# A change to a kernel

A Trainium2 kernel in raw Bass. Each change is traced through the code before it is run; then its result is given, and at the end why.

## The kernel

This version passes the check below. Parts that the changes do not touch are left out, as marked.

~~~python
import concourse.bass as bass
from concourse import mybir
from contextlib import ExitStack
def vit_tower(nc, x0, x1, x2, w0t, w1t, w2t, b012, wft, bf, idx0, idx1, idx2, w_qkv, w_out, b_out, ln_g, ln_b,
              wrt, ew1, eb1, ew2, eb2, c_ident, c_tri, c_interp1, c_interp2, c_iota, out):
    fp32, bf16, i32 = mybir.dt.float32, mybir.dt.bfloat16, mybir.dt.int32
    ALU, ACT, AX = mybir.AluOpType, mybir.ActivationFunctionType, mybir.AxisListType
    ds = bass.ds
    P = 128
    B, T, E = out.shape
    TT = T // P
    NT = B * TT
    GP = 16
    C0, C1, C2 = (a.shape[1] // B for a in (x0, x1, x2))
    T1, T2 = idx1.shape[0] // GP, idx2.shape[0] // GP
    EM = w0t.shape[1]
    KH = E // 2
    HD, HEADS = 16, E // 16
# ... lines 19 to 24 stand in the diff
    KM = KS + NPART
    X0, X1, X2 = GP * C0, GP * C1, GP * C2
    QC = 2 * E // P
    STAGE = (slice(0, 2), slice(2, QC))
    RUNS = {0: ((0, 0, P), (1, 0, E - P), (1, E - P, P)), 1: ((2, 0, P),)}
    NX1, NX2 = X1 // KH, X2 // P
    G1, B2 = GP // NX1, P // T2
    assert X0 + T2 + T1 == P
    NE, _, FF = ew1.shape
    FC = FF // P
# ... lines 35 to 45 left out
    KR, HC = E - P, FC // 2
    w1c_d = nc.dram_tensor("up_rest", (NE, P, FF // 2), fp32).ap()
# ... lines 48 to 51 left out
    with ctx:
        def sb(name, shape, dt=fp32):
            return ctx.enter_context(nc.sbuf_tensor(name, shape, dt))
# ... lines 55 to 82 left out
        lng_b = sb("lng_b", [P, E])
        lnb_b = sb("lnb_b", [P, E])
# ... lines 85 to 87 left out
        n_shared, n_pixels = 17800, 5840
        shared = sb("shared", [P, n_shared])
        pixels = sb("pixels", [P, n_pixels])
        def carve(memory, size):
# ... lines 92 to 113 left out
        g1 = carve(pixels, n_pixels)([T1, GP, B * C1])
        hrow = carve(pixels, n_pixels)([P, B, E])
        xs0 = sb("xs0", [P, TT, GP, C0])
        hr = sb("hr", [P, NT, E])
        st1 = sb("st1", [P, TT, 6])
        mv1 = sb("mv1", [P, TT, 2])
# ... lines 120 to 126 stand in the diff
        qs = [early([KM, HEADS, T], bf16) for p in range(2)]
        ks = [early([KM, HEADS, T], bf16) for p in range(2)]
        v = [sb(f"v{p}", [P, TT, HEADS, 2 * HD]) for p in range(2)]
        negmax = sb("negmax", [P, TT, HEADS])
        nmr = sb("nmr", [P, 2, TT, HH])
        nm = sb("nm", [P, 2, TT, NPART, HH], bf16)
        nmT = sb("nmT", [NPART * HH, 2, T], bf16)
        pT = early([P, HEADS, 2 * T])
# ... lines 135 to 140 stand in the diff
        x1Ts = under_qs([KH, B, NX1, T1])
        w2f = sb("w2f", [P, NX2, E])
        oT = sb("oT", [P, G, T])
        rden = sb("rden", [P, TT, HEADS])
        on = sb("on", [P, TT, HEADS, HD])
        onT = sb("onT", [KH, 2 * T])
        yb = sb("yb", [P, TT, E])
        st2 = sb("st2", [P, TT, 6])
        mv2 = sb("mv2", [P, TT, 2])
        rs2 = sb("rs2", [P, TT])
        var2 = sb("var2", [P, TT])
        yn = sb("yn", [P, TT, E])
        yg = sb("yg", [P, TT, E])
        yl = sb("yl", [P, TT, E])
        st3 = sb("st3", [P, TT, 6])
        mv3 = sb("mv3", [P, TT, 2])
        rs3 = sb("rs3", [P, TT])
        var3 = sb("var3", [P, TT])
        xrow = sb("xrow", [P, NT, E])
        x2T = sb("x2T", [KH, 2 * T])
        lg = sb("lg", [P, NT, NE])
        x2c = sb("x2c", [P, TT, E])
# ... lines 163 to 222 left out
        BK = ps("BK", [P, 8, 512])
        S, ST, M0, M1 = BK[:, 0:HU, :], BK[:, HU:2 * HU, :], BK[:, 6, :], BK[:, 7, :]
        H = [[BK[:, 2 * p + c // HC, c % HC * P:(c % HC + 1) * P] for c in range(FC)] for p in range(2)]
        XT = [BK[:, 4 + p, :] for p in range(2)]
        Y = [BK[:, 6 + p, 0:E] for p in range(2)]
        names = ("ld_const ld_idx0 ld_idx1 ld_idx2 ga0 ga1 ga2 dve_init pool_init ld_pad pool_xs "
                 "pe_xT pe_h pe_x1T pe_q pe_k pe_v pe_s pe_nmT pe_st pe_pv "
# ... lines 230 to 236 stand in the diff
                 "out_done st_w1c ld_b1 pe_b1 dve_b1 r_hot").split()
        s = {n: sem(n) for n in names}
# ... lines 239 to 262 stand in the diff
            if not (isinstance(count, int) and count <= 0):
# ... lines 264 to 270 stand in the diff
                return e, new
            def first(t, e, new):
                w = t % NW
                wait_prev(sp, s["m_s1"], t - NW + 1)
                sp.dma_start(w1a[w][:, :], ew1[ds(e, 1), 0:P, :].rearrange("a k f -> (a k) f"), cond=new) \
# ... lines 276 to 379 left out
        def moe_vector(dve):
            done = [0]
# ... lines 382 to 529 left out
        def _(sp):
# ... lines 531 to 533 left out
            consts = [
# ... lines 535 to 545 left out
                (bout_b[:, :], b_out.partition_broadcast(P)), (lng_b[:, :], ln_g.partition_broadcast(P)),
                (lnb_b[:, :], ln_b.partition_broadcast(P)),
            ]
            for dst, src in consts:
                sp.dma_start(dst, src).then_inc(s["ld_const"], 16)
# ... lines 551 to 565 stand in the diff
                        sp.dma_start(ks[p][at * HD:(at + 1) * HD, :, :],
                                     src[part].rearrange("(d h) t -> d h t", d=HD)).then_inc(s[f"ld_qk{p}"], 16)
                    return
                at = 0
                for nq in range(NPART, 0, -1):
# ... lines 571 to 585 stand in the diff
            sp.dma_start(g1_d.rearrange("(p c) n -> p c n", p=P), g1r[:, :, :]).then_inc(s["st_g1"], 16)
            sp.wait_ge(s["st_g2"], 16)
            sp.wait_ge(s["st_g1"], 16)
            sp.dma_start(g1[:, :, :], g1_d.rearrange("(t g) n -> t g n", g=GP)).then_inc(s["ld_g1"], 16)
            rows = g2_d.rearrange("(t g) (b c) -> b t g c", g=GP, c=C2)
            for b in range(B):
                at = b % B2 * T2
                sp.dma_start(x2r[at:at + T2, b // B2, :].rearrange("t (g c) -> t g c", c=C2), rows[b]) \
                    .then_inc(s["ld_x2"], 16)
            sp.wait_ge(s["act_o2"], 1)
            sp.dma_start(o2_d.rearrange("(k q) e -> q k e", q=P), o2s[:, :, :]).then_inc(s["st_o2"], 16)
# ... lines 597 to 606 stand in the diff
            sp.dma_start(rows[:, :, E:2 * P], xrow[:, :, P:E]).then_inc(s["st_x2"], 16)
            moe_loads(sp)
        @block.tensor
        def _(pe):
# ... lines 611 to 614 left out
            def fold():
# ... lines 616 to 620 left out
                transpose(flat[0:EM, X2 + X1:X2 + X1 + X0], w0s[:, :], X0).then_inc(s["pe_wT"], 1)
                pe.wait_ge(s["act_wT"], 1)
# ... lines 623 to 648 left out
            def level1():
# ... lines 650 to 658 left out
                for b in range(B):
# ... lines 660 to 662 left out
                    if b % 2:
                        last.then_inc(s["pe_o1"], 1)
                pe.wait_ge(s["act_o1"], B // 2)
                pe.wait_ge(s["dve_wf"], 2)
                pe.wait_ge(s["ld_o2"], 16)
            def f_xT(n):
                for c in range(TT):
                    last = transpose(M0[0:X0, c * P:(c + 1) * P], xs0[:, c, :, :].rearrange("p g c -> p (g c)"), P)
                last.then_inc(s["pe_xT"], 1)
            def f_h(n):
                pe.wait_ge(s["act_xT"], n + 1)
                for c in range(TT):
                    last = nc.tensor.matmul(M0[:, c * E:(c + 1) * E], hl[:, c * P:(c + 1) * P],
                                            hrow[:, ds(n, 1), :].rearrange("p a e -> p (a e)"), start=True, stop=True)
                last.then_inc(s["pe_h"], 1)
            def f_x1T(n):
                pe.wait_ge(s["dve_x1"], n + 1)
                for c in range(2):
                    for t in range(TT):
# ... lines 682 to 699 stand in the diff
                if u == 0:
                    pe.wait_ge(s[f"ld_qk{p}"], N_QK * half(i, p) + N_QK)
                wait_prev(pe, s["dve_max"], U * i + u)
                for t in range(TT):
                    for a in range(HU):
# ... lines 705 to 708 left out
            def a_nmT(i, v):
                pe.wait_ge(s["pool_nm"], 2 * i + v + 1)
                for t in range(TT):
                    last = nc.tensor.matmul(M1[0:NPART * HH, t * P:(t + 1) * P],
                                            nm[:, v, t, :, :].rearrange("p a h -> p (a h)"), ident16[:, :],
# ... lines 714 to 722 stand in the diff
                        last = nc.tensor.matmul(ST[:, a, t * T:(t + 1) * T], ks[p][:, h, t * P:(t + 1) * P],
                                                qs[p][:, h, :], start=True, stop=True)
                last.then_inc(s["pe_st"], 1)
# ... lines 726 to 732 stand in the diff
                                                pT[:, GU * g + a, t * T:(t + 1) * T],
                                                start=(t == 0), stop=(t == TT - 1))
                last.then_inc(s["pe_pv"], 1)
# ... lines 736 to 741 stand in the diff
                    last = transpose(M1[:, g * P:(g + 1) * P], oT[:, g, t * P:(t + 1) * P], P)
                last.then_inc(s["pe_oT"], 1)
            def b_onT(j):
                pe.wait_ge(s["dve_on"], TT * j + TT)
# ... lines 746 to 751 left out
            def b_y(j):
                pe.wait_ge(s["act_onT"], j + 1)
# ... lines 754 to 759 left out
            def b_x2T(j):
                pe.wait_ge(s["dve_x2"], j + 1)
                for c in range(2):
                    for t in range(TT):
                        last = transpose(M1[0:KH, (c * TT + t) * P:(c * TT + t + 1) * P],
                                         x2c[:, t, c * KH:(c + 1) * KH], P)
                last.then_inc(s["pe_x2T"], 1)
            def b_lg(j):
# ... lines 768 to 854 stand in the diff
            act.wait_ge(s["ld_const"], n_const)
            def copies():
                act.wait_ge(s["pe_wT"], 1)
                nc.scalar.activation(wT[:, :], BK[0:EM, 0:2, :].rearrange("p b n -> p (b n)")[:, 0:X2 + X1 + X0],
                                     ACT.Copy).then_inc(s["act_wT"], 1)
                act.wait_ge(s["pe_wf"], 1)
                nc.scalar.activation(w2f[:, :, :].rearrange("p (b c) e -> p b c e", c=2),
                                     BK[:, 2:5, 0:2 * E].rearrange("p b (c e) -> p b c e", e=E), ACT.Copy)
                nc.scalar.activation(w1f[:, :, :], BK[0:KH, 5, 0:2 * E].rearrange("p (c e) -> p c e", e=E), ACT.Copy) \
                    .then_inc(s["act_wf"], 1)
                act.wait_ge(s["pe_x2T_"], 1)
                nc.scalar.activation(x2Ts[:, :, :, :].rearrange("p k c t -> p (k c t)"),
                                     BK[:, 0:3, :].rearrange("p b n -> p (b n)"), ACT.Copy).then_inc(s["act_x2T_"], 1)
                act.wait_ge(s["pe_o2"], 1)
                nc.scalar.activation(o2s[:, :, :], BK[:, 7, 0:2 * E].rearrange("p (k e) -> p k e", e=E), ACT.Copy) \
                    .then_inc(s["act_o2"], 1)
                act.wait_ge(s["pe_x1T_"], 1)
                nc.scalar.activation(x1Ts[:, :, :, :].rearrange("p b c t -> p (b c t)"),
                                     BK[0:KH, 0:4, :].rearrange("p b n -> p (b n)"), ACT.Copy).then_inc(s["act_x1T_"], 1)
                for b in range(B // 2):
                    act.wait_ge(s["pe_o1"], b + 1)
                    nc.scalar.activation(hrow[P - T1:P, 2 * b:2 * b + 2, :],
                                         BK[P - T1:P, b, 0:2 * E].rearrange("p (k e) -> p k e", e=E), ACT.Copy) \
                        .then_inc(s["act_o1"], 1)
            def f_xT(n):
# ... lines 880 to 894 stand in the diff
            def f_qk2(n, which, ready, done):
                act.wait_ge(ready, n + 1)
                c = STAGE[which]
                nc.scalar.activation(qk[:, 1, c, :], qkr[:, c, :], ACT.Copy).then_inc(done, 1)
            def f_v(n, p):
                act.wait_ge(s["pe_v"], n + 1)
                wait_prev(act, s["pe_pv"], G * (n - 1))
# ... lines 902 to 914 stand in the diff
                act.wait_ge(s["pe_pv"], G * i + u + 1)
                if u == 0:
                    wait_prev(act, s["pe_oT"], TT * i)
                nc.scalar.activation(oT[:, u, :], M1[:, 0:T], ACT.Copy).then_inc(s["act_oT"], 1)
            def b_onT(j):
                act.wait_ge(s["pe_onT"], j + 1)
                wait_prev(act, s["pe_yat"], j)
                nc.scalar.activation(onT[:, :], M1[0:KH, :], ACT.Copy).then_inc(s["act_onT"], 1)
            def b_x2T(j):
# ... lines 924 to 964 stand in the diff
            nc.vector.memset(ones[:, :], 1.0).then_inc(s["dve_init"], 1)
            for p in range(2):
                nc.vector.memset(v[p][:, :, :, :], 1.0)
                nc.vector.memset(ks[p][KS:KM, :, :], 1.0)
# ... lines 969 to 973 left out
            last.then_inc(s["dve_b"], 1)
# ... lines 975 to 977 left out
            dve.wait_ge(s["pe_wf"], 1)
            nc.vector.tensor_tensor(hbias[:, :], BK[:, 6, E:2 * E], bf_b[:, :], ALU.add)
            nc.vector.tensor_copy(w0f[:, :], BK[0:X0, 6, 0:E]).then_inc(s["dve_wf"], 1)
            dve.wait_ge(s["ld_g1"], 16)
            nc.vector.tensor_copy(g1t[:, :, :].rearrange("t b (g c) -> t b g c", c=C1),
                                  g1[:, :, :].rearrange("t g (b c) -> t b g c", c=C1)).then_inc(s["dve_g1"], 1)
# ... lines 984 to 1001 left out
            def f_h(n):
                dve.wait_ge(s["pe_h"], n + 1)
                dst = hr[:, ds(TT * n, TT), :]
                nc.vector.tensor_tensor(dst, M0[:, 0:TT * E].rearrange("p (t e) -> p t e", e=E),
                                        hbias[:, :].unsqueeze(1).to_broadcast([P, TT, E]), ALU.add) \
                    .then_inc(s["dve_h"], 1)
            def f_hst(n):
                apart(dve)
                dve.wait_ge(s["dve_h"], n + 1)
                wait_prev(dve, s["pool_rs1"], n)
                norm_stats(lambda t: hr[:, ds(TT * n + t, 1), :].rearrange("p a e -> p (a e)"),
                           st1, mv1, s["dve_st1"], s["dve_mv1"], n)
            def f_x1(n):
                dve.wait_ge(s["pool_rs1"], n + 1)
                wait_prev(dve, s["pe_x1T"], n)
                normalize(lambda t: xn1[:, t, :], lambda t: hr[:, ds(TT * n + t, 1), :].rearrange("p a e -> p (a e)"),
                          mv1, rs1).then_inc(s["dve_x1"], 1)
            def f_qk(n, which, ready, done):
                dve.wait_ge(ready, n + 1)
                c = STAGE[which]
                part = qk[:, 0, c, :]
                nc.vector.scalar_tensor_tensor(qkr[:, c, :], M0[:, 0:part.shape[1] * T].rearrange("p (c t) -> p c t", t=T),
                                               1.0, part, ALU.mult, ALU.subtract).then_inc(done, 1)
            def a_max(i, u):
                dve.wait_ge(s["pe_s"], U * i + u + 1)
                if u == 0:
                    wait_prev(dve, s["pool_nm"], 2 * i)
                nc.vector.tensor_reduce(negmax[:, :, HU * u:HU * u + HU].rearrange("p t h -> p h t"),
                                        S[:, :, :].rearrange("p a (t k) -> p a t k", t=TT), AX.X, ALU.max,
                                        negate=True).then_inc(s["dve_max"], 1)
            def b_on(j, t):
# ... lines 1033 to 1041 left out
            def b_yb(j):
                dve.wait_ge(s["pe_yat"], j + 1)
                nc.vector.tensor_tensor(yb[:, :, :], M1[:, 0:TT * E].rearrange("p (t e) -> p t e", e=E),
                                        bout_b[:, :].unsqueeze(1).to_broadcast([P, TT, E]), ALU.add) \
                    .then_inc(s["dve_yb"], 1)
            def b_yst(j):
                apart(dve)
                dve.wait_ge(s["dve_yb"], j + 1)
                norm_stats(lambda t: yb[:, t, :], st2, mv2, s["dve_st2"], s["dve_mv2"], j)
            def b_yn(j):
                dve.wait_ge(s["pool_rs2"], j + 1)
                wait_prev(dve, s["pool_h2"], j)
                normalize(lambda t: yn[:, t, :], lambda t: yb[:, t, :], mv2, rs2).then_inc(s["dve_yn"], 1)
            def b_stats(j):
                apart(dve)
                dve.wait_ge(s["pool_h2"], j + 1)
                wait_prev(dve, s["pool_rs3"], j)
                norm_stats(lambda t: hr[:, ds(TT * j + t, 1), :].rearrange("p a e -> p (a e)"),
                           st3, mv3, s["dve_st3"], s["dve_mv3"], j)
            def b_x2(j):
                dve.wait_ge(s["pool_rs3"], j + 1)
                wait_prev(dve, s["pool_r"], j)
                wait_prev(dve, s["pe_x2T"], j)
                normalize(lambda t: x2c[:, t, :], lambda t: hr[:, ds(TT * j + t, 1), :].rearrange("p a e -> p (a e)"),
# ... lines 1066 to 1109 stand in the diff
            nc.gpsimd.memset(mhalf[:, :], -0.5)
            nc.gpsimd.memset(epsc[:, :], EPS)
            nc.gpsimd.memset(padrow[:, :], 0.0).then_inc(s["pool_init"], 1)
# ... lines 1113 to 1134 left out
            def f_xs(n):
                wait_prev(pool, s["pe_xT"], n)
                nc.gpsimd.tensor_copy(xs0[:, :, :, :].rearrange("p t g c -> p (t g) c"),
                                      g0[:, :, :, ds(n * C0, C0)].rearrange("p t g c -> p (t g) c")) \
                    .then_inc(s["pool_xs"], 1)
            def rsqrt(rs, mv, var, ready, free, added, done, n):
                pool.wait_ge(ready, n + 1)
                wait_prev(pool, free, n)
                nc.gpsimd.tensor_tensor(var[:, :], mv[:, :, 1], epsc[:, :], ALU.add).then_inc(added, 1)
                pool.wait_ge(added, n + 1)
                nc.gpsimd.tensor_tensor(rs[:, :], var[:, :], mhalf[:, :], ALU.pow).then_inc(done, 1)
            def f_qk3(n, which, ready, done):
                pool.wait_ge(ready, n + 1)
                c = STAGE[which]
                nc.gpsimd.tensor_tensor(qk[:, 2, c, :], qkr[:, c, :], qk[:, 1, c, :], ALU.subtract).then_inc(done, 1)
            def a_nm(i, v):
                pool.wait_ge(s["dve_max"], U * i + 2 * v + 2)
# ... lines 1152 to 1154 left out
                nc.gpsimd.tensor_tensor(nm[:, v, :, 0, :], m, one, ALU.mult).then_inc(s["pool_nmp"], 1)
                pool.wait_ge(s["pool_nmp"], at + 1)
                nc.gpsimd.tensor_tensor(rest, m, nm[:, v, :, 0, :], ALU.subtract).then_inc(s["pool_nmp"], 1)
                pool.wait_ge(s["pool_nmp"], at + 2)
                nc.gpsimd.tensor_tensor(nm[:, v, :, 1, :], rest, one, ALU.mult).then_inc(s["pool_nmp"], 1)
# ... lines 1160 to 1201 stand in the diff
    pos = (np.arange(n_out, dtype=np.float32) + np.float32(0.5)) * np.float32(n_in / n_out) - np.float32(0.5)
    pos = np.clip(pos, 0.0, n_in - 1).astype(np.float32)
# ... lines 1204 to 1210 left out
def kernel(**inputs):
# ... lines 1212 to 1217 left out
    B, C, H, _ = x.shape
    T, P = 256, 128
# ... lines 1220 to 1242 left out
    args = [nc.dram_tensor(n, v.shape, mybir.dt.from_np(v.dtype), kind="ExternalInput").ap()
            for n, v in arrays.items()]
    args.append(nc.dram_tensor("out", (B, T, 192), mybir.dt.float32, kind="ExternalOutput").ap())
# ... lines 1246 to 1248 left out
~~~

## The check

Each version is built for the chip and then run in the instruction-level simulator with its race detector on. The run must end, and the outputs must be finite and agree with the reference within bounds. A version can fail by a data race, a semaphore race, a deadlock, NaN or inf, wrong values, a read of memory that it has not written, or a refusal by the build. The simulator fills memory that was never written with NaN and refuses most reads of bytes that still belong to an earlier tile.

## Change 1, to the kernel above

~~~diff
--- before.py
+++ after.py
@@ -19,6 +19,7 @@
     U, HU = 4, HEADS // 4
     HH = HEADS // 2
     G, GU = HEADS // 4, 4
+    TURN = (1, 0, 2, 3)
     NPART = 3
     QPART, KPART = (0, 1, 2, 0, 1, 0), (0, 0, 0, 1, 1, 2)
     KS = len(QPART) * HD
@@ -120,7 +121,6 @@
         rs1 = sb("rs1", [P, TT])
         var1 = sb("var1", [P, TT])
         xn1 = sb("xn1", [P, TT, E])
-        x1T = sb("x1T", [KH, 2, T])
         early = carve(shared, n_shared)
         qk = early([P, NPART, QC, T], bf16)
         qkr = early([P, QC, T])
@@ -135,6 +135,10 @@
         x2r = early([P, B // B2, X2])
         x2Ts = early([P, B // B2, NX2, P])
         o2s = early([P, B // B2, E])
+        x1T_ = [sb("x1T", [KH, 2, T])]
+        over_x2 = carve(shared, n_shared)
+        over_x2([P, NPART * QC * T // 2 + QC * T + 2 * HEADS * T + HEADS * 2 * T])
+        x1T_.append(over_x2([KH, 2, T]))
         under_qs = carve(shared, n_shared)
         under_qs([P, 5 * 2 * T])
         g1t = under_qs([T1, B, X1])
@@ -230,7 +234,7 @@
                  "pe_oT pe_onT pe_yat pe_x2T pe_lg act_xT act_x1T act_q act_k act_nmT act_exp "
                  "act_oT act_onT act_x2T dve_max pool_nmp pool_nm dve_on dve_rden dve_h dve_st1 dve_mv1 dve_x1 dve_q dve_k pool_q3 pool_k3 act_q2 act_k2 act_v "
                  "dve_yb dve_st2 dve_mv2 dve_yn dve_st3 dve_mv3 dve_x2 dve_lg pool_rs1 pool_rs2 pool_rs3 "
-                 "pe_wT act_wT pe_wf act_wf dve_wf dve_g1 dve_b pe_x2T_ act_x2T_ pe_o2 act_o2 st_o2 ld_x2 ld_o2 pe_x1T_ act_x1T_ pe_o1 act_o1 st_g2 st_g1 ld_g1 st_qk0 st_qk1 ld_qk0 ld_qk1 ld_mx0 ld_mx1 pool_var1 pool_var2 pool_var3 pool_ln pool_h2 pool_r "
+                 "pe_wT act_wT pe_wf act_wf dve_wf dve_g1 dve_b pe_x2T_ act_x2T_ pe_o2 act_o2 st_o2 ld_x2 ld_o2 pe_x1T_ act_x1T_ pe_o1 act_o1 st_g2 st_g1 ld_g1 st_qA0 st_qA1 st_qB0 st_qB1 ld_qk0 ld_qk1 ld_mx0 ld_mx1 pool_var1 pool_var2 pool_var3 pool_ln pool_h2 pool_r "
                  "r_dve r_ls r_exp r_cnt pe_rank pe_tot r_id r_tab r_meta oh_hi oh_lo oh_id oh_pe st_x2 "
                  "m_x0 m_x1 m_x2 m_x3 m_wa0 m_wa1 m_wa2 m_wb0 m_wb1 m_wb2 m_b0 m_b1 m_b2 m_tr m_xT m_s1 m_gelu m_s2 m_y "
                  "m_sc0 m_sc1 m_sc2 m_sc3 ld_p0 ld_p1 ld_p2 ld_p3 ld_p4 ld_p5 ld_p6 ld_p7 c_first c_out "
@@ -239,24 +243,20 @@
         N_QK = 16 * (NPART + len(KPART))
         n_const = 16 * 19
         block = ctx.enter_context(nc.Block())
-        def over_images(eng, step):
-            step(-2, 0, True, False, False, False, False)
-            step(-1, 1, True, True, False, False, False)
-            step(0, 0, True, True, True, False, False)
-            step(1, 1, True, True, True, True, False)
-            step(2, 0, True, True, True, True, True)
+        def over_images(eng, step, low, high, first):
+            def present(i):
+                return lambda d: 0 <= i + d < B
+            def everywhere(d):
+                return True
+            for i in range(-high, first):
+                step(i, i % 2, present(i))
             with eng.Fori(1, B // 2 - 2) as k:
-                step(2 * k + 1, 1, True, True, True, True, True)
-                step(2 * k + 2, 0, True, True, True, True, True)
-            step(B - 3, (B - 3) % 2, True, True, True, True, True)
-            step(B - 2, (B - 2) % 2, False, True, True, True, True)
-            step(B - 1, (B - 1) % 2, False, False, True, True, True)
-            step(B, B % 2, False, False, False, True, True)
-            step(B + 1, (B + 1) % 2, False, False, False, False, True)
+                step(2 * k + first - 2, first % 2, everywhere)
+                step(2 * k + first - 1, 1 - first % 2, everywhere)
+            for i in range(first + B - 6, B - low):
+                step(i, i % 2, present(i))
         def apart(eng):
             eng.wait_ge(s["ld_const"], n_const)
-        def more(n):
-            return not isinstance(n, int) or n + 1 < B
         def half(i, p):
             return (i - p) // 2
         def wait_prev(eng, which, count):
@@ -264,7 +264,7 @@
                 eng.wait_ge(which, count)
         def moe_loads(sp):
             sp.wait_ge(s["r_tab"], 1)
-            sp.wait_ge(s["st_w1c"], 32)
+            sp.wait_ge(s["st_w1c"], 32 * NE)
             def chosen(t):
                 e = sp.value_load(tab[0:1, t:t + 1], min_val=0, max_val=NE - 1)
                 new = None if t < NW else sp.value_load(r_new[0:1, t:t + 1], min_val=0, max_val=1)
@@ -551,15 +551,22 @@
             sp.dma_start(b1r[:, :], eb1).then_inc(s["ld_b1"], 16)
             sp.wait_ge(s["pool_init"], 4)
             sp.dma_start(x2_d[NT * P:NT * P + P, :], padrow[:, :]).then_inc(s["ld_pad"], 16)
+            def a_mx(m, p, v):
+                sp.wait_ge(s["act_nmT"], 2 * m + v + 1)
+                sp.dma_start(qs[p][KS:KM, v * HH:(v + 1) * HH, :], nmT[:, v, :]).then_inc(s[f"ld_mx{v}"], 16)
             def st_qk(n, p, which):
                 apart(sp)
                 sp.wait_ge(s["pool_k3" if which else "pool_q3"], n + 1)
                 for c, lo, hi in RUNS[which]:
                     at, w = (c * P + lo) % E, (c * P + lo) // E
                     sp.dma_start(qk_d[p, w][:, at:at + hi - lo, :].rearrange("b r t -> r b t"), qk[lo:hi, :, c, :]) \
-                        .then_inc(s[f"st_qk{p}"], 16)
-            def ld_qk(p, m, which):
-                sp.wait_ge(s[f"st_qk{p}"], 64 * m + 16 * which + 48)
+                        .then_inc(s[f"st_q{'B' if which else 'A'}{p}"], 16)
+            def ld_qk(n, p, which):
+                m = half(n, p)
+                wait_prev(sp, s["pe_st"], U * (n - 1))
+                sp.wait_ge(s[f"st_qA{p}"], 48 * m + 48)
+                if which:
+                    sp.wait_ge(s[f"st_qB{p}"], 16 * m + 16)
                 src = qk_d[p, which]
                 if which:
                     for at, part in enumerate(KPART):
@@ -571,15 +578,22 @@
                     sp.dma_start(qs[p][at * HD:(at + nq) * HD, :, :],
                                  src[0:nq].rearrange("b (d h) t -> b d h t", d=HD)).then_inc(s[f"ld_qk{p}"], 16)
                     at += nq
-            def step(i, p, ta, tb, att, clo, fin):
-                n, q = i + 1, 1 - p
-                if tb:
-                    m = half(n, q)
-                    st_qk(n, q, 0)
-                    ld_qk(q, m, 0)
-                    st_qk(n, q, 1)
-                if tb:
-                    ld_qk(q, m, 1)
+            def st_up(e):
+                for h in range(2):
+                    sp.dma_start(w1c_d[ds(e, 1), h * KR:(h + 1) * KR, :].rearrange("a k f -> (a k) f"),
+                                 ew1[ds(e, 1), P:E, h * (FF // 2):(h + 1) * (FF // 2)].rearrange("a k f -> (a k) f")) \
+                        .then_inc(s["st_w1c"], 16)
+            def step(i, p, on):
+                if on(2):
+                    st_qk(i + 2, p, 1)
+                    ld_qk(i + 2, p, 0)
+                    ld_qk(i + 2, p, 1)
+                if on(1):
+                    a_mx(i + 1, 1 - p, 0)
+                    st_up(i + 1)
+                    a_mx(i + 1, 1 - p, 1)
+                if on(3):
+                    st_qk(i + 3, 1 - p, 0)
             sp.wait_ge(s["ga2"], 16 * (T2 * GP // P))
             sp.dma_start(g2_d.rearrange("(p c) n -> p c n", p=P), g2[:, :, :]).then_inc(s["st_g2"], 16)
             sp.wait_ge(s["ga1"], 16 * (T1 * GP // P))
@@ -597,10 +611,8 @@
             sp.wait_ge(s["st_o2"], 16)
             sp.wait_ge(s["dve_g1"], 1)
             sp.dma_start(hrow[X0:X0 + T2, :, :], o2_d.rearrange("(b t) e -> t b e", t=T2)).then_inc(s["ld_o2"], 16)
-            for h in range(2):
-                sp.dma_start(w1c_d[:, h * KR:(h + 1) * KR, :], ew1[:, P:E, h * (FF // 2):(h + 1) * (FF // 2)]) \
-                    .then_inc(s["st_w1c"], 16)
-            over_images(sp, step)
+            assert NE == B
+            over_images(sp, step, 1, 3, 3)
             sp.wait_ge(s["pool_r"], B)
             rows = x2_d[0:NTOK, :].rearrange("(p t) e -> p t e", t=NT)
             sp.dma_start(rows[:, :, 0:E], xrow[:, :, :]).then_inc(s["st_x2"], 16)
@@ -682,18 +694,18 @@
                         last = transpose(M0[0:KH, (c * TT + t) * P:(c * TT + t + 1) * P],
                                          xn1[:, t, c * KH:(c + 1) * KH], P)
                 last.then_inc(s["pe_x1T"], 1)
-            def f_qk(n, which, free, done):
+            def f_qk(n, p, which, free, done):
                 pe.wait_ge(free, n + 1)
                 for c in range(QC)[STAGE[which]]:
                     for k in range(2):
                         last = nc.tensor.matmul(M0[:, c % 2 * T:(c % 2 + 1) * T], wqkv[:, k, c * P:(c + 1) * P],
-                                                x1T[:, k, :], start=(k == 0), stop=(k == 1))
+                                                x1T_[p][:, k, :], start=(k == 0), stop=(k == 1))
                 last.then_inc(done, 1)
-            def f_v(n):
-                pe.wait_ge(s["dve_k"], n + 1)
+            def f_v(n, p):
+                pe.wait_ge(s["act_x1T"], n + 1)
                 for t in range(TT):
                     for c in range(2):
-                        last = nc.tensor.matmul(M0[:, t * E:(t + 1) * E], x1T[:, c, t * P:(t + 1) * P],
+                        last = nc.tensor.matmul(M0[:, t * E:(t + 1) * E], x1T_[p][:, c, t * P:(t + 1) * P],
                                                 wqkv[:, c, 2 * E:3 * E], start=(c == 0), stop=(c == 1))
                 last.then_inc(s["pe_v"], 1)
             def a_s(i, p, u):
@@ -714,9 +726,9 @@
                                             start=True, stop=True)
                 last.then_inc(s["pe_nmT"], 1)
             def a_st(i, p, u):
-                if u % 2 == 0:
+                if u in (1, 2):
                     pe.wait_ge(s[f"ld_mx{u // 2}"], 16 * (i + 1))
-                wait_prev(pe, s["act_exp"], U * i + u)
+                wait_prev(pe, s["act_exp"], U * i + TURN.index(u))
                 for t in range(TT):
                     for a in range(HU):
                         h = HU * u + a
@@ -726,7 +738,7 @@
             def a_pv(i, p, g):
                 if g == 0:
                     pe.wait_ge(s["act_v"], i + 1)
-                pe.wait_ge(s["act_exp"], U * i + -(-GU * (g + 1) // HU))
+                pe.wait_ge(s["act_exp"], U * i + g + 2)
                 for t in range(TT):
                     for a in range(GU):
                         last = nc.tensor.matmul(M1[32 * a:32 * a + 32, 0:T], v[p][:, t, GU * g + a, :],
@@ -736,6 +748,7 @@
             def b_oT(j, t):
                 if t == 0:
                     pe.wait_ge(s["act_oT"], G * j + G)
+                    apart(pe)
                 else:
                     pe.wait_ge(s["dve_on"], TT * j + t)
                 for g in range(G):
@@ -768,87 +781,97 @@
                 pe.wait_ge(s["act_x2T"], j + 1)
                 for t in range(TT):
                     for c in range(2):
-                        last = nc.tensor.matmul(M0[:, t * NE:(t + 1) * NE],
+                        last = nc.tensor.matmul(M0[:, TT * E + t * NE:TT * E + (t + 1) * NE],
                                                 x2T[:, (c * TT + t) * P:(c * TT + t + 1) * P], wr[:, c, :],
                                                 start=(c == 0), stop=(c == 1))
                 last.then_inc(s["pe_lg"], 1)
-            def step(i, p, ta, tb, att, clo, fin):
-                n2, n, j, j2 = i + 2, i + 1, i - 1, i - 2
-                if att:
-                    a_s(i, p, 0)
-                if clo:
-                    pe.wait_ge(s["act_oT"], G * j + 2)
-                    a_pv(j, 1 - p, 2)
-                if tb:
-                    wait_prev(pe, s["dve_lg"], j2)
-                    f_x1T(n)
-                if clo:
-                    b_oT(j, 0)
-                if att:
-                    a_s(i, p, 1)
-                if clo:
-                    b_oT(j, 1)
-                if tb:
-                    f_qk(n, 0, s["act_x1T"], s["pe_q"])
-                if att:
-                    a_s(i, p, 2)
-                    if clo:
-                        pe.wait_ge(s["dve_on"], TT * j + TT)
-                    a_nmT(i, 0)
-                if tb:
-                    f_qk(n, 1, s["dve_q"], s["pe_k"])
-                if att:
-                    a_s(i, p, 3)
-                if clo:
-                    if att:
-                        pe.wait_ge(s["act_nmT"], 2 * i + 1)
-                    b_onT(j)
-                if att:
-                    a_st(i, p, 0)
-                if clo:
-                    b_y(j)
-                if ta:
-                    pe.wait_ge(s["pool_xs"], n2 + 1)
-                if tb:
-                    f_v(n)
-                if att:
-                    pe.wait_ge(s["dve_yb"], j + 1) if clo else pe.wait_ge(s["act_nmT"], 2 * i + 1)
-                    a_nmT(i, 1)
-                if ta:
-                    if tb:
-                        apart(pe)
-                        pe.wait_ge(s["act_v"], n + 1)
-                    f_xT(n2)
-                if att:
-                    a_st(i, p, 1)
-                if fin:
-                    if att:
+            def step(i, p, on):
+                q = 1 - p
+                if on(-2):
+                    if on(-1):
+                        pe.wait_ge(s["dve_yb"], i)
+                    else:
+                        wait_prev(pe, s["act_x2T"], i - 2)
+                    b_x2T(i - 2)
+                if on(0):
+                    a_st(i, p, 2)
+                if on(1):
+                    a_s(i + 1, q, 1)
+                if on(3):
+                    if on(1):
+                        pe.wait_ge(s["act_v"], i + 2)
+                    else:
+                        wait_prev(pe, s["dve_k"], i + 3)
+                    pe.wait_ge(s["pool_xs"], i + 4)
+                    f_xT(i + 3)
+                if on(0):
+                    if on(-2):
+                        pe.wait_ge(s["act_x2T"], i - 1)
+                    elif on(-1):
+                        pe.wait_ge(s["dve_yb"], i)
+                    else:
                         pe.wait_ge(s["act_nmT"], 2 * i + 2)
-                    elif clo:
-                        pe.wait_ge(s["dve_yb"], j + 1)
-                    b_x2T(j2)
-                if ta:
-                    f_h(n2)
-                if att:
-                    a_st(i, p, 2)
-                    pe.wait_ge(s["act_x2T"], j2 + 1) if fin else pe.wait_ge(s["act_nmT"], 2 * i + 2)
                     a_pv(i, p, 0)
-                if fin:
-                    if ta:
-                        pe.wait_ge(s["dve_h"], n2 + 1)
-                    elif tb:
-                        pe.wait_ge(s["act_v"], n + 1)
-                    else:
-                        wait_prev(pe, s["dve_lg"], j2)
-                    b_lg(j2)
-                if att:
                     a_st(i, p, 3)
+                if on(3):
+                    f_h(i + 3)
+                if on(0):
                     pe.wait_ge(s["act_oT"], G * i + 1)
                     a_pv(i, p, 1)
+                if on(1):
+                    a_s(i + 1, q, 2)
+                if on(0):
+                    pe.wait_ge(s["act_oT"], G * i + 2)
+                    a_pv(i, p, 2)
+                if on(-2):
+                    b_lg(i - 2)
+                if on(1):
+                    if on(0):
+                        pe.wait_ge(s["act_oT"], G * i + 3)
+                    a_nmT(i + 1, 0)
+                    a_s(i + 1, q, 3)
+                if on(0):
+                    if on(1):
+                        pe.wait_ge(s["act_nmT"], 2 * i + 3)
+                    b_oT(i, 0)
+                if on(3):
+                    if on(-2):
+                        pe.wait_ge(s["dve_lg"], i - 1)
+                    f_x1T(i + 3)
+                if on(0):
+                    b_oT(i, 1)
+                if on(3):
+                    f_qk(i + 3, q, 0, s["act_x1T"], s["pe_q"])
+                if on(0):
+                    b_onT(i)
+                if on(1):
+                    a_st(i + 1, q, 1)
+                if on(2):
+                    a_s(i + 2, p, 0)
+                if on(1):
+                    if on(0):
+                        pe.wait_ge(s["act_onT"], i + 1)
+                    else:
+                        pe.wait_ge(s["act_nmT"], 2 * i + 3)
+                    a_nmT(i + 1, 1)
+                if on(3):
+                    f_qk(i + 3, q, 1, s["dve_q"], s["pe_k"])
+                if on(0):
+                    if on(1):
+                        pe.wait_ge(s["act_nmT"], 2 * i + 4)
+                    b_y(i)
+                if on(1):
+                    a_st(i + 1, q, 0)
+                if on(2):
+                    if on(3):
+                        pe.wait_ge(s["dve_k"], i + 4)
+                    else:
+                        pe.wait_ge(s["act_v"], i + 2)
+                    f_v(i + 2, p)
             fold()
             level2()
             level1()
-            over_images(pe, step)
+            over_images(pe, step, -2, 3, 3)
             moe_tensor(pe)
         @block.scalar
         def _(act):
@@ -880,15 +903,14 @@
                 act.wait_ge(s["pe_xT"], n + 1)
                 wait_prev(act, s["pe_h"], n)
                 nc.scalar.activation(hl[0:X0, :], M0[0:X0, 0:T], ACT.Copy).then_inc(s["act_xT"], 1)
-            def f_x1T(n):
+            def f_x1T(n, p):
                 act.wait_ge(s["pe_x1T"], n + 1)
-                wait_prev(act, s["pe_v"], n)
-                nc.scalar.activation(x1T[:, :, :].rearrange("p c t -> p (c t)"), M0[0:KH, :], ACT.Copy) \
+                wait_prev(act, s["pe_v"], n - 1)
+                nc.scalar.activation(x1T_[p][:, :, :].rearrange("p c t -> p (c t)"), M0[0:KH, :], ACT.Copy) \
                     .then_inc(s["act_x1T"], 1)
             def f_qk(n, p, which, ready, done):
                 act.wait_ge(ready, n + 1)
-                if which == 0:
-                    wait_prev(act, s[f"st_qk{1 - p}"], 64 * half(n + 1, 1 - p))
+                wait_prev(act, s[f"st_q{'B' if which else 'A'}{1 - p}"], (16 if which else 48) * half(n + 1, 1 - p))
                 part = qk[:, 0, STAGE[which], :]
                 nc.scalar.activation(part, M0[:, 0:part.shape[1] * T].rearrange("p (c t) -> p c t", t=T), ACT.Copy) \
                     .then_inc(done, 1)
@@ -902,13 +924,12 @@
                 nc.scalar.activation(v[p][:, :, :, 0:HD],
                                      M0[:, 0:TT * E].rearrange("p (t h d) -> p t h d", t=TT, d=HD), ACT.Copy) \
                     .then_inc(s["act_v"], 1)
-            def a_nmT(i, p, v):
+            def a_nmT(i, v):
                 act.wait_ge(s["pe_nmT"], 2 * i + v + 1)
+                wait_prev(act, s[f"ld_mx{v}"], 16 * i)
                 nc.scalar.activation(nmT[:, v, :], M1[0:NPART * HH, 0:T], ACT.Copy).then_inc(s["act_nmT"], 1)
-                act.wait_ge(s["act_nmT"], 2 * i + v + 1)
-                act.dma_start(qs[p][KS:KM, v * HH:(v + 1) * HH, :], nmT[:, v, :]).then_inc(s[f"ld_mx{v}"], 16)
             def a_exp(i, u):
-                act.wait_ge(s["pe_st"], U * i + u + 1)
+                act.wait_ge(s["pe_st"], U * i + TURN.index(u) + 1)
                 wait_prev(act, s["pe_pv"], G * (i - 1) + (HU * u + HU - 1) // GU + 1)
                 nc.scalar.activation(pT[:, HU * u:HU * u + HU, :], ST[:, :, :], ACT.Exp).then_inc(s["act_exp"], 1)
             def a_oT(i, u):
@@ -924,41 +945,41 @@
                 act.wait_ge(s["pe_x2T"], j + 1)
                 wait_prev(act, s["pe_lg"], j)
                 nc.scalar.activation(x2T[:, :], M1[0:KH, :], ACT.Copy).then_inc(s["act_x2T"], 1)
-            def step(i, p, ta, tb, att, clo, fin):
-                n2, n, j, j2 = i + 2, i + 1, i - 1, i - 2
-                if clo:
-                    a_oT(j, 2)
-                if tb:
-                    f_x1T(n)
-                    f_qk(n, 1 - p, 0, s["pe_q"], s["act_q"])
-                if att:
-                    a_nmT(i, p, 0)
-                if tb:
-                    f_qk2(n, 0, s["dve_q"], s["act_q2"])
-                    f_qk(n, 1 - p, 1, s["pe_k"], s["act_k"])
-                if clo:
-                    b_onT(j)
-                if tb:
-                    f_qk2(n, 1, s["dve_k"], s["act_k2"])
-                if att:
-                    a_exp(i, 0)
-                if tb:
-                    f_v(n, 1 - p)
-                if att:
-                    a_nmT(i, p, 1)
-                if ta:
-                    f_xT(n2)
-                if att:
-                    a_exp(i, 1)
-                if fin:
-                    b_x2T(j2)
-                if att:
+            def step(i, p, on):
+                q = 1 - p
+                if on(2):
+                    f_qk2(i + 2, 1, s["dve_k"], s["act_k2"])
+                if on(1):
+                    f_v(i + 1, q)
+                if on(-2):
+                    b_x2T(i - 2)
+                if on(0):
                     a_exp(i, 2)
+                if on(3):
+                    f_xT(i + 3)
+                if on(0):
                     a_oT(i, 0)
                     a_exp(i, 3)
                     a_oT(i, 1)
+                    a_oT(i, 2)
+                if on(1):
+                    a_nmT(i + 1, 0)
+                if on(3):
+                    f_x1T(i + 3, q)
+                    f_qk(i + 3, q, 0, s["pe_q"], s["act_q"])
+                if on(0):
+                    b_onT(i)
+                if on(3):
+                    f_qk2(i + 3, 0, s["dve_q"], s["act_q2"])
+                if on(1):
+                    a_nmT(i + 1, 1)
+                    a_exp(i + 1, 1)
+                if on(3):
+                    f_qk(i + 3, q, 1, s["pe_k"], s["act_k"])
+                if on(1):
+                    a_exp(i + 1, 0)
             copies()
-            over_images(act, step)
+            over_images(act, step, -2, 3, 3)
             moe_scalar(act)
         @block.vector
         def _(dve):
@@ -1066,44 +1087,43 @@
                           mv3, rs3).then_inc(s["dve_x2"], 1)
             def b_lg(j):
                 dve.wait_ge(s["pe_lg"], j + 1)
-                nc.vector.tensor_copy(lg[:, ds(TT * j, TT), :], M0[:, 0:TT * NE].rearrange("p (t e) -> p t e", e=NE)) \
+                nc.vector.tensor_copy(lg[:, ds(TT * j, TT), :], M0[:, TT * E:TT * E + TT * NE].rearrange("p (t e) -> p t e", e=NE)) \
                     .then_inc(s["dve_lg"], 1)
-            def step(i, p, ta, tb, att, clo, fin):
-                n2, n, j, j2 = i + 2, i + 1, i - 1, i - 2
-                if att:
-                    a_max(i, 0)
-                if clo:
-                    b_on(j, 0)
-                if att:
-                    a_max(i, 1)
-                if clo:
-                    b_on(j, 1)
-                if tb:
-                    f_qk(n, 0, s["act_q"], s["dve_q"])
-                if att:
-                    a_max(i, 2)
-                if tb:
-                    f_qk(n, 1, s["act_k"], s["dve_k"])
-                if att:
-                    a_max(i, 3)
-                if clo:
-                    b_yb(j)
-                if clo:
-                    b_yst(j)
-                if fin:
-                    b_x2(j2)
-                if clo:
-                    b_yn(j)
-                if ta:
-                    f_h(n2)
-                    f_hst(n2)
-                if clo:
-                    b_stats(j)
-                if fin:
-                    b_lg(j2)
-                if ta:
-                    f_x1(n2)
-            over_images(dve, step)
+            def step(i, p, on):
+                if on(-1):
+                    b_yst(i - 1)
+                if on(1):
+                    a_max(i + 1, 1)
+                if on(-1):
+                    b_yn(i - 1)
+                if on(3):
+                    f_h(i + 3)
+                    f_hst(i + 3)
+                if on(1):
+                    a_max(i + 1, 2)
+                if on(3):
+                    f_x1(i + 3)
+                if on(-2):
+                    b_lg(i - 2)
+                if on(0):
+                    b_on(i, 0)
+                if on(1):
+                    a_max(i + 1, 3)
+                if on(0):
+                    b_on(i, 1)
+                if on(3):
+                    f_qk(i + 3, 0, s["act_q"], s["dve_q"])
+                if on(-1):
+                    b_stats(i - 1)
+                if on(3):
+                    f_qk(i + 3, 1, s["act_k"], s["dve_k"])
+                if on(-1):
+                    b_x2(i - 1)
+                if on(0):
+                    b_yb(i)
+                if on(2):
+                    a_max(i + 2, 0)
+            over_images(dve, step, -2, 3, 3)
             moe_vector(dve)
         @block.gpsimd
         def _(pool):
@@ -1160,42 +1180,45 @@
                 pool.wait_ge(s["pool_nmp"], at + 3)
                 nc.gpsimd.tensor_tensor(nm[:, v, :, 2, :], rest, nm[:, v, :, 1, :], ALU.subtract) \
                     .then_inc(s["pool_nm"], 1)
-            def step(i, p, ta, tb, att, clo, fin):
-                n2, n, j, j2 = i + 2, i + 1, i - 1, i - 2
-                if att:
-                    a_nm(i, 0)
-                if tb:
-                    f_qk3(n, 0, s["act_q2"], s["pool_q3"])
-                if att:
-                    a_nm(i, 1)
-                if tb:
-                    f_qk3(n, 1, s["act_k2"], s["pool_k3"])
-                if clo:
-                    hj = hr[:, ds(TT * j, TT), :]
-                    rsqrt(rs2, mv2, var2, s["dve_mv2"], s["dve_yn"], s["pool_var2"], s["pool_rs2"], j)
-                    pool.wait_ge(s["dve_yn"], j + 1)
-                    nc.gpsimd.tensor_tensor(yg[:, :, :], yn[:, :, :], lng_b[:, :].unsqueeze(1).to_broadcast([P, TT, E]),
-                                            ALU.mult).then_inc(s["pool_ln"], 1)
-                    pool.wait_ge(s["pool_ln"], 2 * j + 1)
-                    nc.gpsimd.tensor_tensor(yl[:, :, :], yg[:, :, :], lnb_b[:, :].unsqueeze(1).to_broadcast([P, TT, E]),
-                                            ALU.add).then_inc(s["pool_ln"], 1)
-                    pool.wait_ge(s["pool_ln"], 2 * j + 2)
-                    nc.gpsimd.tensor_tensor(hj, hj, yl[:, :, :], ALU.add).then_inc(s["pool_h2"], 1)
-                    apart(pool)
-                    pool.wait_ge(s["pool_h2"], j + 1)
-                if fin:
-                    hj2 = hr[:, ds(TT * j2, TT), :]
-                    pool.wait_ge(s["dve_x2"], j2 + 1)
-                    nc.gpsimd.tensor_copy(xrow[:, ds(TT * j2, TT), :], x2c[:, :, :])
-                    nc.gpsimd.tensor_tensor(hj2, hj2, x2c[:, :, :], ALU.add).then_inc(s["pool_r"], 1)
-                if ta:
-                    rsqrt(rs1, mv1, var1, s["dve_mv1"], s["dve_x1"], s["pool_var1"], s["pool_rs1"], n2)
-                if clo:
-                    rsqrt(rs3, mv3, var3, s["dve_mv3"], s["dve_x2"], s["pool_var3"], s["pool_rs3"], j)
-                if ta and more(n2):
-                    f_xs(n2 + 1)
-            f_xs(0)
-            over_images(pool, step)
+            def ln(j):
+                hj = hr[:, ds(TT * j, TT), :]
+                pool.wait_ge(s["dve_yn"], j + 1)
+                nc.gpsimd.tensor_tensor(yg[:, :, :], yn[:, :, :], lng_b[:, :].unsqueeze(1).to_broadcast([P, TT, E]),
+                                        ALU.mult).then_inc(s["pool_ln"], 1)
+                pool.wait_ge(s["pool_ln"], 2 * j + 1)
+                nc.gpsimd.tensor_tensor(yl[:, :, :], yg[:, :, :], lnb_b[:, :].unsqueeze(1).to_broadcast([P, TT, E]),
+                                        ALU.add).then_inc(s["pool_ln"], 1)
+                pool.wait_ge(s["pool_ln"], 2 * j + 2)
+                nc.gpsimd.tensor_tensor(hj, hj, yl[:, :, :], ALU.add).then_inc(s["pool_h2"], 1)
+                apart(pool)
+                pool.wait_ge(s["pool_h2"], j + 1)
+            def res(j):
+                hj = hr[:, ds(TT * j, TT), :]
+                pool.wait_ge(s["dve_x2"], j + 1)
+                nc.gpsimd.tensor_copy(xrow[:, ds(TT * j, TT), :], x2c[:, :, :])
+                nc.gpsimd.tensor_tensor(hj, hj, x2c[:, :, :], ALU.add).then_inc(s["pool_r"], 1)
+            def step(i, p, on):
+                if on(2):
+                    f_qk3(i + 2, 1, s["act_k2"], s["pool_k3"])
+                if on(-2):
+                    res(i - 2)
+                if on(4):
+                    f_xs(i + 4)
+                if on(-1):
+                    rsqrt(rs2, mv2, var2, s["dve_mv2"], s["dve_yn"], s["pool_var2"], s["pool_rs2"], i - 1)
+                if on(1):
+                    a_nm(i + 1, 0)
+                if on(3):
+                    rsqrt(rs1, mv1, var1, s["dve_mv1"], s["dve_x1"], s["pool_var1"], s["pool_rs1"], i + 3)
+                if on(-1):
+                    ln(i - 1)
+                if on(1):
+                    a_nm(i + 1, 1)
+                if on(-1):
+                    rsqrt(rs3, mv3, var3, s["dve_mv3"], s["dve_x2"], s["pool_var3"], s["pool_rs3"], i - 1)
+                if on(3):
+                    f_qk3(i + 3, 0, s["act_q2"], s["pool_q3"])
+            over_images(pool, step, -2, 4, 2)
             moe_gpsimd(pool)
 def _interpolation(n_in, n_out):
     import numpy as np
~~~

### Trace

1. The hunks in order.
 - `TURN` is added: the order of the score groups.
 - `x1T` becomes `x1T_[0]`, plus `x1T_[1]` carved in `shared` over `x2r`.
 - `st_qk0/1` split into `st_qA*` and `st_qB*`.
 - `over_images` takes `low, high, first` and passes each step a predicate.
 - `st_w1c` is waited at `32 * NE`.
 - SP gains `a_mx` (formerly on ACT), a `pe_st` wait in `ld_qk`, and `st_up` per expert.
 - PE `f_v`, `a_st` and `a_pv` get new waits, `f_qk` takes `x1T_[p]`, and `b_oT` gets an `apart`; `b_lg` moves to columns `TT * E` onward of `M0`; the step is reordered.
 - ACT, DVE and Pool steps are reordered. DVE `b_lg` reads the moved columns.

2. Sizes. T=256, E=192, TT=2, HEADS=12, QC=3, U=4, HU=3, G=3, GU=4. The copy shapes fit B=16, NX1=2, NX2=6, B2=8. For `early`, qk is 1152 words, qkr 768, qs and ks 6144, pT 6144: 14208, which equals the skip in `over_x2`. So `x1T_[1]` is words 14208..14719, inside `x2r` (1536 words). ACT passes `act.wait_ge(s["pe_x2T_"], 1)` in `copies` before its first write there, which follows the transposes out of `x2r`. `early` ends at 17664, below 17800. The value of NE is not printed, so `assert NE == B` cannot be settled; the rest assumes 16.

3. Loop ranges. `Fori(1, 6)` gives k=1..5. With first=3: static -3..2, loop 3..12, then 13 to 14 (SP) or 13 to 17. `everywhere` is right: i+3 ≤ 15 and i-2 ≥ 1. Pool with first=2: static -4..1, loop 2..11, tail 12..17; i+4 ≤ 15 and i-2 ≥ 0. `f_xs(0)` runs at i=-4. SP calls `st_up` for 0..15, 32 each, matching `32 * NE`.

4. Is `qk` overwritten under its stores? ACT `f_qk(n)` waits A at `48 * half(n+1, 1-p)`. For n=1 that is 48, image 0's three runs. n=2 gives 48 on the other parity. B is 16 per image. K rows come from chunks 1 and 2, and `ld_qk` with which=1 waits both A and B. A of image i+4 is issued only after the wait for A of i+2, so no foreign increments meet the wait. Closed.

5. `qs`, `ks` and `nmT`. `ld_qk(n)` waits `pe_st` ≥ 4(n-1), which covers every `a_st` up to image n-2. PE completes matmuls in order, so `a_s` of that image is covered too. `a_mx(n)` follows that `ld_qk` on SP. ACT reuses `nmT[:, v]` after `ld_mx{v}` ≥ 16i. `qk_d` reuse: A(i+3) follows SP's `pe_st` wait for image i, and PE by then had passed the full `ld_qk` count of image i+1. Closed.

6. `TURN`. PE order is 1, 0, 2, 3, and ACT issues exps 1, 0, 2, 3. PV group 0 (heads 0..3) needs exps 0 and 1, count 2. Group 1 needs 3 and group 2 needs 4: `g + 2`. Heads of u=0,1 need ld_mx0, waited at u=1; u=2,3 need ld_mx1, waited at u=2. Closed.

7. `x1T_` slots. ACT `f_x1T(n)` waits `pe_v` ≥ n-1, so `f_v(n-2)` is done. `f_x1T(i+3, q)` and `f_v(i+2, p)` use the right parity.

8. Bank 7 (`M1`) in step i. The sequence is x2T(i-2) after `dve_yb` ≥ i; pv0 after `act_x2T` ≥ i-1; pv1 and pv2 after `act_oT` 3i+1 and 3i+2; nmT(i+1,0) after 3i+3; oT after `act_nmT` 2i+3; oT1 and onT after `dve_on`; nmT(i+1,1) after `act_onT`; y after 2i+4. At i=17, x2T(15) waits `act_x2T` ≥ 15. All ordered.

9. Deadlock, middle step. PE's waits reach: `act_v(i+1)` (ACT's second item); `pool_xs` of i+3 (Pool step i-1); `dve_max` in the order 1, 2, 3, then 0 of the next image; `ld_mx0` of i+1, where SP first needs `pool_k3` of i+2 and `pe_st` of image i, both earlier. `f_v(i+2)` waits `dve_k` of i+3. DVE reaches that after `b_stats(i-1)`, which needs Pool `ln(i-1)`, which needs `b_yn(i-1)` early in the same DVE step. No cycle appears.

10. Bank 6 (`M0`) in step i. f_xT(i+3) follows `act_v` ≥ i+2. f_h(i+3) follows `act_xT` and writes columns 0..383, which DVE `f_h(i+3)` reads: `nc.vector.tensor_tensor(dst, M0[:, 0:TT * E]...`. The next PE write to M0 is `b_lg(i-2)`, into columns 384..415 of the same 2 KiB bank. The old step had `pe.wait_ge(s["dve_h"], n2 + 1)` before `b_lg`; that wait is gone.

11. Does another wait order DVE `f_h(i+3)` before `b_lg(i-2)`? Between them PE waits `act_oT` 3i+1, `act_exp` 4i+3, `dve_max` ≥ 4(i+1)+2, `act_oT` 3i+2, `act_exp` 4i+4 and `act_x2T` i-1. The `dve_max` value is met by `a_max(i+1, 1)`, which DVE issues before `b_yn` and `f_h(i+3)`. The ACT items before those counts wait only on PE work that does not depend on `dve_h`. The `b_x2` behind `act_x2T` belongs to DVE step i-1. So nothing orders the pair, for i=2..12. At i=2, `b_lg(0)` meets `f_h(5)`; DVE may even still sit in `b_yn(1)` waiting for `pool_rs2`.

12. Does the disjoint column range help? The Trainium skill's PSUM page states that a TensorE write against a VectorE read in one bank and quadrant collides even at disjoint columns, and asks for guarding by bank. Both accesses span all 128 partitions. This is an unordered bank conflict, though no byte is shared. A detector that compares only bytes would not see it.

13. Other M0 places. f_x1T waits `dve_lg` and `dve_x1`, the latter behind DVE `f_h`. f_qk0, f_qk1 and f_v follow `act_x1T`, `dve_q` and `dve_k`. Tail: `f_v(15)` at i=13 follows `dve_on`, behind DVE `b_lg(11)`. `b_lg(12)` at i=14 follows `act_x2T`, behind ACT `f_v(15)`. `b_lg(15)` follows `dve_x2` ≥ 16, behind DVE `b_lg(14)`. These hold; only the pair of step 11 is open.

14. Weighing. Slots, counts, queues and the carve hold. The one fault is the lost `dve_h` order between DVE's read of `M0` and PE's `b_lg` into the same bank, first met around i=2. The forecast is a reported PSUM bank conflict; the main doubt is whether the detector works by bank or by byte.

Verdict before the run: it fails with a data race (chance of passing: 42 in 100).

### Result

The version failed with a data race.

~~~text
PsumBankConflict: PSUM bank conflict (core 0): PE WRITE(BK) and the earlier DVE READ(BK) both use PSUM bank 6, partitions 0-31, and nothing orders them: the earlier instruction is DVE instruction #104 and engine PE is only synchronized with DVE instructions through #101.
Prior Instruction I-9849 : DVE TensorTensor wait:S[pe_h]>=6 out=[dt.float32@hr_set+1920:[[6144, 128], [1, 384]]] in=[dt.float32@BK_set+3072:[[4096, 128], [1, 384]], dt.float32@hbias_set:[[192, 128], [0, 2], [1, 192]]] op=AluOpType.add  update:S[dve_h]++1
Current Instruction I-5330 :  PE Matmult wait:S[act_x2T]>=1 out=[dt.float32@BK_set+3456:[[4096, 128], [1, 16]]] in=[dt.float32@wr_set:[[32, 96], [1, 16]], dt.float32@x2T_set:[[512, 96], [1, 128]]] start_tensor_calc=True stop_tensor_calc=False tile_size=(128, 128) tile_position=(0, 0) 
~~~

## Trying a fix

Step 11 found this fault. PSUM bank 6 is `M0`; the `pe_h` >= 6 wait marks DVE `f_h(5)`, and PE's `act_x2T` >= 1 marks `b_lg(0)`, both at i=2. A repair can restore the dropped `dve_h` wait ahead of `b_lg` wherever `f_h` runs.

~~~diff
--- before.py
+++ after.py
@@ -825,4 +825,6 @@
                     a_pv(i, p, 2)
                 if on(-2):
+                    if on(3):
+                        pe.wait_ge(s["dve_h"], i + 4)
                     b_lg(i - 2)
                 if on(1):
~~~

`f_h(i + 3)` raises `dve_h` to i + 4, so the bank read ends before `b_lg(i - 2)` writes. No cycle should arise: DVE first needs `a_max(i + 1, 1)`, `b_yn(i - 1)` and `pe_h`, all fed by PE work issued earlier. In steps 13 to 17 no `f_h` runs, and the other `M0` pairs have waits. The remaining risk is a second fault in the large reorder or in left-out lines; passing is likelier than not. Chance of passing: 82 in 100.

The patched version passed the check.

The run confirms that waiting for `dve_h` at i + 4 before `b_lg(i - 2)` is enough for the check; the patched version was not run on a chip. The patch cures the fault: it orders DVE's bank read before PE's write and keeps the reorder and the moved columns. It gives up the overlap of `b_lg(i - 2)` with DVE's `f_h(i + 3)`. The printed code shows no other place to mend.

## Why change 1 failed

The deciding rule, from the message and the Trainium skill's PSUM page alike, is that PE and DVE must be ordered per bank and quadrant. That page measured collisions even at disjoint columns, with an error raised and wrong reads, so on a chip the run can end with that error and wrong data where the two accesses overlap in time. Before the change, `pe.wait_ge(s["dve_h"], n2 + 1)` ahead of `b_lg(j2)` protected these lines.

The trace in hindsight. Steps 10 to 12 decided it and hold: the dropped wait, the `dve_max` value that stops at `a_max(i+1, 1)`, and the rule by bank. One detail of step 11 is wrong: not every ACT item before those counts waits on PE work, since `f_qk2(i + 2, 1, s["dve_k"], s["act_k2"])` waits for DVE. That count comes from DVE step i-1, ahead of `f_h(i + 3)`, so the conclusion stands.

Step 2 left open the value of NE. The Matmult output `[1, 16]` shows NE = 16, and the build got past `assert NE == B`. The row of 6144 elements in `hr` is 32 × 192, which with TT=2 gives B=16, a value that step 2 had only found fitting.

Step 14 doubted whether the detector works by bank or by byte. The message settles that it works by bank, since columns 384..399 and 0..383 share no byte. The patched version passed, so the check found no second fault behind this one.

To carry over. When a pipelined step is reordered and a result is moved to free columns of a shared PSUM bank, check that some wait still orders every two accesses by different engines among TensorE, VectorE and ScalarE to that bank and quadrant, since disjoint columns do not replace it.
